# Time-mix with decaying scan, gated projection, layer norm and GELU FFN

A Trainium2 kernel in Tile, and a series of changes to it. Each change is traced through the code, then its result is given.

The kernel walks blocks of 512 tokens, and within a block it steps over sixteen FFN units `n` while the time-mix work of the same and the next block is woven between them. TensorE forms split products in PSUM: 32-bit weights are held as high and low terms, FFN weights scaled by `WS` with the low term in float16. VectorE and ScalarE evacuate the sums, run the decay scan and the normalisations, and GpSimd computes all but the first of the reciprocal deviations. SBUF is divided between the pool `wide`, most of it the 62 slots of tag `q`, and the pool `const`; many split weights are kept in DRAM and reloaded for later blocks. Dependencies between tiles order the engines, and `tc.manual_schedule` keeps the written order on the engines it lists.

## The inputs

The reference program's inputs, by name, type and shape:

~~~text
L0_attn_x: float32 [4, 1024, 512]
L0_attn_time_mix_k: float32 [512]
L0_attn_time_mix_r: float32 [512]
L0_attn_Wk: float32 [704, 512]
L0_attn_Wr: float32 [704, 512]
L0_attn_Wv: float32 [512, 704]
L0_attn_time_decay: float32 [704]
L0_attn_ln_gamma: float32 [512]
L0_attn_ln_beta: float32 [512]
L0_ffn_W0: float32 [2048, 512]
L0_ffn_bias0: float32 [2048]
L0_ffn_W1: float32 [512, 2048]
L0_ffn_bias1: float32 [512]
~~~

## The kernel

This version passes the check below.

~~~python
from collections import defaultdict
from contextlib import ExitStack
from functools import partial
import concourse.bass as bass
import concourse.tile as tile
from concourse import mybir
from concourse.masks import make_identity
from concourse._compat import with_exitstack
F16 = mybir.dt.float16
F32 = mybir.dt.float32
F32R = mybir.dt.float32r
I32 = mybir.dt.int32
AF = mybir.ActivationFunctionType
ALU = mybir.AluOpType
P = 128
EPS = 1e-5
@with_exitstack
def time_mix_and_gelu_ffn(
    ctx: ExitStack,
    tc: tile.TileContext,
    x: bass.AP,
    mix_k: bass.AP,
    mix_r: bass.AP,
    wkT: bass.AP,
    wrT: bass.AP,
    wvT: bass.AP,
    decay: bass.AP,
    gamma: bass.AP,
    beta: bass.AP,
    w0T: bass.AP,
    bias0: bass.AP,
    w1T: bass.AP,
    bias1: bass.AP,
    out: bass.AP,
):
    nc = tc.nc
    B, T, C = x.shape
    HID = wkT.shape[1]
    N = w0T.shape[1]
    TB = 512
    NS = TB // P
    NC = C // P
    NN = N // P
    Q = 32
    QS = 62
    RAW_OUT = 1
    WV_FIRST = {0: 12, 1: 13, 2: 15, 3: 15, 5: 15}
    S = 4096.0
    WS = 4096.0
    MASK = -4096
    OWN = dict(tag="q", bufs=QS)
    NF = HID // P
    H0 = NF * P
    HF = P // 2
    assert HID - H0 == HF and TB == C
    blocks = [(b, t) for b in range(B) for t in range(0, T, TB)]
    LAST = len(blocks) - 1
    def pool(name, bufs, **kw):
        return ctx.enter_context(tc.tile_pool(name=name, bufs=bufs, **kw))
    wide = pool("wide", 1)
    const = pool("const", 1)
    ps_mm = pool("ps_mm", 4, space=bass.MemoryType.PSUM)
    ps_e = pool("ps_e", 4, space=bass.MemoryType.PSUM)
    dram = pool("dram", 1, space=bass.MemoryType.DRAM)
    def part(name, dtype=F32R, tag="q", bufs=QS):
        return wide.tile([P, TB], dtype, tag=tag, name=name, bufs=bufs)
    def pair(name):
        both = wide.tile([P, 2, TB], F16, tag="q", name=name, bufs=QS)
        return both[:, 0, :], both[:, 1, :]
    def temp(name):
        return const.tile([P, TB], F32, tag="s", name=name, bufs=6)
    def small(shape, tag, name, bufs=2):
        return const.tile(shape, F32, tag=tag, name=name, bufs=bufs)
    def bank(name):
        return ps_mm.tile([P, TB], F32, tag="mm", name=name)
    def tokens_of(i, s):
        b, t0 = blocks[i]
        return b, slice(t0 + s * P, t0 + (s + 1) * P)
    def load_x(i, name, amid=()):
        xs = const.tile([P, NS, C], F32, tag="x", name=f"{name}_{i}")
        for s in range(NS):
            for load in amid[s : s + 1]:
                load()
            b, rows = tokens_of(i, s)
            if i == 0 and s == 0 and name == "x":
                half = C // 2
                nc.scalar.dma_start(xs[:, s, half:], x[b, rows, half:])
                nc.sync.dma_start(xs[:, s, :half], x[b, rows, :half])
            else:
                nc.sync.dma_start(xs[:, s, :], x[b, rows, :])
        return xs
    FIRST = 3
    sources = (wkT, wrT)
    raw_w, made = {}, set()
    def load_raw(kind, h):
        w = part(f"w{'kr'[kind]}_{h}", F32)
        raw_w[kind, h] = w.rearrange("p (c k) -> p c k", c=NC)
        src = sources[kind].rearrange("(c p) k -> p c k", p=P)
        nc.sync.dma_start(raw_w[kind, h], src[:, :, h * P : (h + 1) * P])
    ident = part("ident", F32)[:, :P]
    make_identity(nc, ident)
    nhalf = const.tile([P, NS], F32, name="nhalf")
    nc.vector.memset(nhalf, -0.5)
    eps_sb = const.tile([P, 1], F32, name="eps_sb")
    nc.vector.memset(eps_sb, EPS)
    mix_rows = part("mix_rows", F32)[: 2 * NC, :P]
    mix_sb = const.tile([P, 2 * NC], F32, name="mix_sb")
    rest_sb = const.tile([P, 2 * NC], F32, name="rest_sb")
    mk_sb, mr_sb = mix_sb[:, :NC], mix_sb[:, NC:]
    ND = NF + 1
    late_rows = part("late_rows", F32)[: ND + NN, :P]
    nc.gpsimd.memset(late_rows[:, HF:], 0.0)
    late_sb = const.tile([P, ND + NN], F32, name="late_sb")
    w_sb, b0_sb = late_sb[:, :ND], late_sb[:, ND:]
    def rows_of(ap):
        return ap.rearrange("(c p) -> c p", p=P)
    def load_late_rows():
        nc.sync.dma_start(late_rows[:NF], rows_of(decay[:H0]))
        nc.sync.dma_start(
            late_rows[NF:ND, :HF], decay[H0:].rearrange("(c p) -> c p", p=HF)
        )
        nc.sync.dma_start(late_rows[ND:], rows_of(bias0))
    def load_mix_rows():
        nc.scalar.dma_start(mix_rows[:NC], rows_of(mix_k))
        nc.scalar.dma_start(mix_rows[NC:], rows_of(mix_r))
    with tc.manual_schedule(engines={nc.sync.engine, nc.scalar.engine}):
        x_now = load_x(
            0,
            "x",
            (
                lambda: None,
                load_mix_rows,
                lambda: [load_raw(0, h) for h in range(FIRST)],
                load_late_rows,
            ),
        )
        for h in range(FIRST):
            load_raw(1, h)
    raw_half = part("raw_half", F32).rearrange("p (two c k) -> p two c k", two=2, c=NC)
    gamma_sb = const.tile([P, C], F32, name="gamma_sb")
    beta_sb = const.tile([P, C], F32, name="beta_sb")
    b1_sb = const.tile([P, C], F32, name="b1_sb")
    wv_raw, wv = {}, {}
    def load_late_constants():
        for h in range(NF + 1):
            wv_raw[h] = part(f"wvraw_{h}", F32)
        for h in range(NF):
            nc.sync.dma_start(wv_raw[h], wvT[h * P : (h + 1) * P, :])
        for half in range(2):
            nc.sync.dma_start(wv_raw[NF][half * HF : (half + 1) * HF], wvT[H0:, :])
        nc.sync.dma_start(gamma_sb, gamma.partition_broadcast(P))
        nc.sync.dma_start(beta_sb, beta.partition_broadcast(P))
        nc.sync.dma_start(b1_sb, bias1.partition_broadcast(P))
    def split(hi, lo, raw):
        nc.scalar.activation(hi, raw, AF.Copy, scale=WS)
        nc.vector.scalar_tensor_tensor(lo, raw, WS, hi.bitcast(F32), ALU.mult, ALU.subtract)
    G = TB // P
    w0h, w0l, w0ls, w0l_pairs = {}, {}, {}, {}
    w0l_dram = [dram.tile([P, G, NC, P], F16, name=f"w0d_{g}") for g in range(NN // G)]
    w0_raw = {}
    def load_w0(g, c, **home):
        w0_raw[c, g] = raw = part(f"w0raw_{g}_{c}", F32, **home)
        nc.sync.dma_start(raw, w0T[c * P : (c + 1) * P, g * TB : (g + 1) * TB])
    def split_w0(g, c):
        if c % 2 == 0:
            w0l_pairs[g] = pair(f"w0l_{c}_{g}")
        w0h[c, g], w0l[c, g] = part(f"w0h_{c}_{g}"), w0l_pairs[g][c % 2]
        split(w0h[c, g], w0l[c, g], w0_raw.pop((c, g)))
    def store_w0l(g):
        for c in range(NC):
            terms = w0l[c, g].rearrange("p (n k) -> p n k", k=P)
            stores.append((w0l_dram[g][:, :, c, :], terms))
    def load_w0l(i, n):
        if i > 1 or i == 1 and n >= G:
            w0ls[i, n] = part(f"w0l_{i}_{n}", F16, tag="w0l", bufs=2)
            g, k = divmod(n, G)
            src = w0l_dram[g][:, k].rearrange("p c k -> p (c k)")
            nc.sync.dma_start(w0ls[i, n], src)
    w1_dram = [
        [dram.tile([P, C], dtype, name=f"w1d_{n}_{p}") for p, dtype in enumerate((F32R, F16))]
        for n in range(NN)
    ]
    w1_raw = {}
    stores, late_stores = [], []
    def store_weights():
        while stores:
            nc.sync.dma_start(*stores.pop(0))
    def load_w1_raw(n):
        w1_raw[n] = part(f"w1raw_{n}", F32)
        nc.sync.dma_start(w1_raw[n], w1T[n * P : (n + 1) * P, :])
    def as_stored(ap, p):
        return ap.bitcast(F32) if p == 0 else ap
    def load_w1(i, n):
        name = f"w1_{i}_{n}"
        if i == LAST and n >= NN - 2:
            w1 = [part(f"{name}_0"), pair(f"{name}_1")[0]]
        else:
            w1 = [
                part(f"{name}_0", tag="w1", bufs=2),
                part(f"{name}_1", F16, tag="w1l", bufs=2),
            ]
        if i == 0:
            split(*w1, w1_raw.pop(n))
        for p in range(2):
            sbuf, kept = as_stored(w1[p], p), as_stored(w1_dram[n][p], p)
            if i == 0:
                stores.append((kept, sbuf))
            else:
                nc.sync.dma_start(sbuf, kept)
        return w1
    kr_dram = {
        (kind, h): [dram.tile([P, TB], F32R, name=f"krd_{kind}_{h}_{p}") for p in range(3)]
        for kind in range(2)
        for h in range(NF)
    }
    half_w = [part(f"half_w_{kind}", tag="half", bufs=2) for kind in range(2)]
    half_w = [w.rearrange("p (c two k) -> p c two k", c=NC, two=2) for w in half_w]
    def truncated(raw, name, home=None):
        u = (home or temp)(name)
        nc.vector.tensor_scalar(u.bitcast(I32), raw.bitcast(I32), MASK, None, ALU.bitwise_and)
        return u
    begun = {}
    def begin_kr(kind, h, home):
        raw = raw_w[kind, h].rearrange("p c k -> p (c k)")
        u = truncated(raw, f"wu_{kind}_{h}", home)
        d = home(f"wd_{kind}_{h}")
        nc.vector.tensor_sub(d, raw, u)
        return u, d
    def split_kr(block, kind, h, **home):
        made.add((kind, h))
        name = f"{kind}_{h}"
        u, d = begun.pop((kind, h), None) or begin_kr(kind, h, temp)
        home = home or dict(tag="kr", bufs=6)
        terms = [part(f"wt_{name}_{p}", **home) for p in range(3)]
        nc.scalar.copy(terms[0], u)
        nc.scalar.activation(terms[1], d, AF.Copy, scale=S)
        nc.vector.scalar_tensor_tensor(terms[2], d, -S, u, ALU.mult, ALU.add)
        later = late_stores if (kind, h) == (1, NF - 1) else stores
        for p in range(3):
            later.append((kr_dram[kind, h][p].bitcast(F32), terms[p].bitcast(F32)))
        return [t.rearrange("p (c k) -> p c k", c=NC) for t in terms]
    def split_half():
        u = truncated(raw_half.rearrange("p two c k -> p (two c k)"), "half_u")
        u = u.rearrange("p (two c k) -> p two c k", two=2, c=NC)
        for kind in range(2):
            nc.scalar.copy(half_w[kind][:, :, 0, :], u[:, kind])
            nc.vector.tensor_sub(half_w[kind][:, :, 1, :], raw_half[:, kind], u[:, kind])
    def split_wv(h):
        raw = wv_raw[h]
        u = truncated(raw, f"vu_{h}")
        d = temp(f"vd_{h}")
        nc.vector.tensor_sub(d, raw, u)
        if h < NF:
            wv[h] = [part(f"wv_{h}_{p}") for p in range(3)]
            nc.scalar.copy(wv[h][0], u)
            nc.scalar.activation(wv[h][1], d, AF.Copy, scale=S)
            nc.vector.scalar_tensor_tensor(wv[h][2], d, -S, u, ALU.mult, ALU.add)
        else:
            wv[h] = [part(f"wv_{h}_{p}") for p in range(2)]
            for p, (top, low) in enumerate(((u, d), (d, u))):
                nc.scalar.activation(wv[h][p][:HF], top[:HF], AF.Copy, scale=-S)
                nc.scalar.activation(wv[h][p][HF:], low[HF:], AF.Copy, scale=-S)
    def load_kr(j, kind, h):
        terms = [part(f"kr_{j}_{kind}_{h}_{p}", tag="kr", bufs=6) for p in range(3)]
        for p in range(3):
            nc.sync.dma_start(terms[p].bitcast(F32), kr_dram[kind, h][p].bitcast(F32))
        return [t.rearrange("p (c k) -> p c k", c=NC) for t in terms]
    def split_x(raw, name):
        u = truncated(raw, f"u{name}")
        h, l, m = (part(f"{p}{name}") for p in "hlm")
        nc.scalar.copy(h, u)
        yield
        nc.vector.tensor_sub(l, raw, u)
        yield
        nc.vector.scalar_tensor_tensor(m, l.bitcast(F32), -S, u, ALU.mult, ALU.add)
        return h, l, m
    xnT = const.tile([P, NC, TB + 1], F32, name="xnT")
    last = const.tile([P, NC, 1], F32, name="last")
    carry = const.tile([P, NF + 1], F32, name="carry")
    def rstd_of(var, name):
        n = var.shape[1]
        r = small([P, n], f"rstd{n}", name)
        nc.gpsimd.tensor_scalar_add(r, var, EPS)
        nc.gpsimd.tensor_tensor(r, r, nhalf[:, :n], ALU.pow)
        return r
    def stats_of(mv, s, src, name):
        st6 = small([P, 6], "st6", name)
        nc.vector.bn_stats(st6, src)
        nc.vector.bn_aggr(mv[:, s, :], st6)
    def normalize(dst, src, mean, rstd):
        nc.vector.tensor_scalar(dst, src, mean, rstd, ALU.subtract, ALU.mult)
    norm = {}
    def norm_stats(i, xs, *ss):
        if 0 in ss:
            norm[i] = small([P, NS, 2], "mv", f"mvx_{i}")
        for s in ss:
            stats_of(norm[i], s, xs[:, s, :], f"stx_{i}_{s}")
        if NS - 1 in ss:
            norm[i] = norm[i], rstd_of(norm[i][:, :, 1], f"rx_{i}")
    def norm_apply(i, xs):
        mv, rstd = norm.pop(i)
        for s in range(NS):
            normalize(xs[:, s, :], xs[:, s, :], mv[:, s, 0:1], rstd[:, s : s + 1])
    def transposed(xn, first=0, end=(P // Q) ** 2):
        src = xn.rearrange("p s (c i a) -> p s c i a", c=NC, a=Q)
        dst = xnT[:, :, 1:].rearrange("p c (s j b) -> p s c j b", s=NS, b=Q)
        for k in range(first, end):
            j, i = divmod(k, P // Q)
            nc.vector.transpose(
                dst[i * Q : (i + 1) * Q, :, :, j, :],
                src[j * Q : (j + 1) * Q, :, :, i, :],
            )
    x16s, xks, xrs = {}, {}, {}
    def half_tile(name):
        return const.tile([P, TB], F16, tag="h16", name=name, bufs=2 * NC)
    def x16_tile(i, c):
        return half_tile(f"x16_{i}_{c}")
    def x16(i, c):
        x16s[i, c] = x16_tile(i, c)
        nc.scalar.copy(x16s[i, c], xnT[:, c, 1:])
    parts_now = {}
    def scaled_now(i, c):
        parts_now[i, c] = [temp(f"x{k}_{i}_{c}") for k in "kr"]
        for kind, dst in enumerate(parts_now[i, c]):
            j = kind * NC + c
            nc.scalar.activation(
                dst, xnT[:, c, 1:], AF.Identity, scale=rest_sb[:, j : j + 1]
            )
    def mixed(i, c):
        t0 = blocks[i][1]
        prior, now = xnT[:, c, :TB], xnT[:, c, 1:]
        if t0 > 0:
            nc.gpsimd.tensor_copy(xnT[:, c, 0:1], last[:, c, :])
        else:
            nc.vector.tensor_copy(xnT[:, c, 0:1], now[:, 0:2][:, 1:2])
        if t0 + TB < T:
            nc.gpsimd.tensor_copy(last[:, c, :], xnT[:, c, TB : TB + 1])
        xk, xr = parts_now.pop((i, c))
        nc.vector.scalar_tensor_tensor(
            xk, prior, mk_sb[:, c : c + 1], xk, ALU.mult, ALU.add
        )
        yield
        nc.vector.scalar_tensor_tensor(
            prior, prior, mr_sb[:, c : c + 1], xr, ALU.mult, ALU.add
        )
        xks[i, c], xrs[i, c] = xk, prior
    def split_xk(i, c):
        xks[i, c] = yield from split_x(xks[i, c], f"k_{i}_{c}")
    def split_xr(i, c):
        xrs[i, c] = yield from split_x(xrs[i, c], f"r_{i}_{c}")
    def ffn_input(i):
        xf = [
            (part(f"xf_{i}_{c}", tag="xf", bufs=4), x16s.pop((i, c))) for c in range(NC)
        ]
        for wide_x, half_x in xf:
            nc.scalar.copy(wide_x, half_x)
        return xf
    def product(dst, w, src, c):
        return nc.tensor.matmul(dst, w[:, c, :], src, start=(c == 0), stop=(c == NC - 1))
    def first_inputs(xs, behind):
        pts = [ps_e.tile([P, TB], F32, tag="pe", name=f"pt_0_{c}") for c in range(NC)]
        idle = bank("idle")
        mix_t, late_t = idle[:, P : P + 2 * NC], idle[:, 2 * P : 2 * P + ND + NN]
        mv = small([P, NS, 2], "mv", "mvx_0")
        dev = small([P, NS], f"rstd{NS}", "rx_0")
        rstds = {}
        for c in range(NC):
            xks[0, c] = part(f"xk_0_{c}", F32)
            xrs[0, c] = part(f"xr_0_{c}", F32)
        zeros = nc.const_aps.tensor(0.0, (P, P), F32)
        def busy(n):
            for _ in range(n):
                nc.tensor.matmul(idle[:, :P], zeros, zeros, start=True, stop=True)
        def stats(s):
            stats_of(mv, s, xs[:, s, :], f"stx_0_{s}")
            rstds[s] = rstd_of(mv[:, s, 1:], f"rx_0_{s}")
        def first_stats():
            halves = small([P, 2, 6], "st12", "stx_0_0")
            six = small([P, 6], "st6", "stx_0_1")
            rstds[0] = dev[:, :1]
            for half in range(2):
                cols = slice(half * C // 2, (half + 1) * C // 2)
                nc.vector.bn_stats(halves[:, half, :], xs[:, 0, cols])
            nc.vector.bn_aggr(mv[:, 0, :], halves.rearrange("p h k -> p (h k)"))
            nc.scalar.activation(rstds[0], mv[:, 0, 1:], AF.Sqrt, bias=eps_sb)
            nc.vector.bn_stats(six, xs[:, 1, :])
            nc.vector.reciprocal(rstds[0], rstds[0])
            normalized(0, slice(0, P))
            normalized(0, slice(P, C))
            nc.vector.bn_aggr(mv[:, 1, :], six)
            rstds[1] = rstd_of(mv[:, 1, 1:], "rx_0_1")
        def normalized(s, cols=slice(0, C)):
            normalize(xs[:, s, cols], xs[:, s, cols], mv[:, s, 0:1], rstds[s])
        def turned(s):
            for c in range(NC):
                nc.tensor.transpose(
                    pts[c][:, s * P : (s + 1) * P], xs[:, s, c * P : (c + 1) * P], ident
                )
        def mixed_first(kind, c, a, b):
            src = pts[c]
            dst = (xks, xrs)[kind][0, c]
            scaled_x = dst if kind == 0 else temp(f"ar_0_{c}")
            j = kind * NC + c
            m = mix_sb[:, j : j + 1]
            scaled = nc.scalar.activation(
                scaled_x[:, a:b], src[:, a:b], AF.Identity, scale=rest_sb[:, j : j + 1]
            )
            def add(a, b, before):
                return nc.vector.scalar_tensor_tensor(
                    dst[:, a:b], src[:, before], m, scaled_x[:, a:b], ALU.mult, ALU.add
                )
            if a == 0:
                add(0, 1, slice(1, 2))
                a = 1
            return scaled, add(a, b, slice(a - 1, b - 1))
        def products(c, cols):
            for h, pk in enumerate(pks):
                product(pk[:, cols], raw_w[0, h], xks[0, c][:, cols], c)
        with tc.manual_schedule(
            engines={nc.scalar.engine, nc.vector.engine, nc.tensor.engine}
        ):
            nc.scalar.activation(dev[:, 1:2], eps_sb, AF.Sqrt)
            busy(9)
            nc.tensor.transpose(mix_t, mix_rows, ident[: 2 * NC, : 2 * NC])
            first_stats()
            nc.scalar.copy(mix_sb, mix_t)
            nc.scalar.activation(rest_sb, mix_t, AF.Identity, bias=1.0, scale=-1.0)
            turned(0)
            busy(2)
            pks = [bank(f"pk_0_{h}") for h in range(FIRST)]
            groups = [(0,), (1,), (2, 3), ()]
            for tiles, following in zip(groups, groups[1:]):
                cols = slice(tiles[0] * P, (tiles[-1] + 1) * P)
                for c in range(NC):
                    if c == NC // 2 + (tiles == (0,)):
                        for s in following:
                            normalized(s)
                    mixed_first(0, c, cols.start, cols.stop)
                for c in range(NC):
                    if c == NC - len(following):
                        for s in following:
                            turned(s)
                    products(c, cols)
                if tiles == (0,):
                    stats(2)
                    stats(3)
                elif tiles == (1,):
                    nc.tensor.transpose(late_t, late_rows, ident[: ND + NN, : ND + NN])
            for c in range(NC):
                scaled, added = mixed_first(1, c, 0, TB)
            nc.scalar.copy(late_sb, late_t)
            nc.scalar.activation(w_sb, w_sb, AF.Exp)
            scaled = nc.scalar.activation(w_sb, w_sb, AF.Exp, scale=-1.0)
        behind.enter_context(tc.issue_after(scaled.ins))
        behind.enter_context(tc.issue_after(added.ins))
        def first_x16(c):
            x16s[0, c] = x16_tile(0, c)
            nc.scalar.copy(x16s[0, c], pts[c])
            nc.scalar.copy(last[:, c, :], pts[c][:, TB - 1 :])
        return first_x16, pks
    def finished(*steps):
        for work in steps:
            for _ in work or ():
                pass
    def woven(works, jobs):
        def steps():
            for job in jobs:
                yield from job() or ()
                yield
        others = steps()
        while works:
            next(others, None)
            works = [w for w in works if next(w, works) is None]
        finished(others)
    gs, ghs, ks = {}, {}, {}
    def scanned(j, h, hw, dst, src):
        t0 = blocks[j][1]
        nc.vector.tensor_tensor_scan(
            dst[:hw],
            w_sb[:hw, h : h + 1].to_broadcast([hw, TB]),
            src[:hw],
            0.0 if t0 == 0 else carry[:hw, h : h + 1],
            ALU.mult,
            ALU.add,
        )
        if t0 + TB < T:
            nc.gpsimd.tensor_copy(carry[:hw, h : h + 1], dst[:hw, TB - 1 : TB])
    def state_tile(j, h):
        gs[j, h] = part(f"g_{j}_{h}", F32)
        return gs[j, h]
    def gated(j, h, r):
        g = gs[j, h]
        nc.vector.tensor_mul(g, g, r)
        yield
        if j >= RAW_OUT:
            gs[j, h] = yield from split_x(g, f"g_{j}_{h}")
    def gated_half(j, st, r):
        if j >= RAW_OUT:
            g = temp(f"gh_{j}")
            nc.vector.tensor_mul(g[:HF], st[:HF], r)
            yield
            u, l = temp(f"gu_{j}"), temp(f"gl_{j}")
            nc.vector.tensor_scalar(
                u[:HF].bitcast(I32), g[:HF].bitcast(I32), MASK, None, ALU.bitwise_and
            )
            yield
            ghs[j] = part(f"gh_{j}")
            nc.scalar.copy(ghs[j][:HF], u[:HF])
            nc.vector.tensor_sub(l[:HF], g[:HF], u[:HF])
            nc.scalar.copy(ghs[j][HF:], l[:HF])
            return
        def tokens(ap, odd):
            return ap.rearrange("p (s two t) -> p s two t", two=2, t=P)[:, :, odd, :]
        ghs[j] = part(f"gh_{j}", F32)[:, : NS // 2 * P]
        ghs[j] = ghs[j].rearrange("p (s t) -> p s t", t=P)
        for odd in range(2):
            nc.vector.tensor_mul(
                ghs[j][odd * HF : (odd + 1) * HF], tokens(st[:HF], odd), tokens(r, odd)
            )
            yield
    def raw_k(j, h, pk=None):
        if pk is None:
            pk = bank(f"pk_{j}_{h}")
            for c in range(NC):
                product(pk, raw_w[0, h], xks[j, c], c)
        def after():
            rk = temp(f"rk_{j}_{h}")
            nc.scalar.activation(rk, pk, AF.Relu)
            yield
            scanned(j, h, P, state_tile(j, h), rk)
        return after
    def raw_r(j, h):
        pr = bank(f"pr_{j}_{h}")
        for c in range(NC):
            state["pr"] = product(pr, raw_w[1, h], xrs[j, c], c)
        def after():
            yield from gated(j, h, pr)
        return after
    def raw_halves(j):
        sums = [bank(f"pkr_{j}_{q}") for q in range(2)]
        for c in range(NC):
            for q, sum_ in enumerate(sums):
                rows = slice(q * HF, (q + 1) * HF)
                for out_, kind, src in (
                    (sum_[:HF], 0, xks[j, c]),
                    (sum_[HF:], 1, xrs[j, c]),
                ):
                    nc.tensor.matmul(
                        out_,
                        raw_half[rows, kind, c, :],
                        src[rows],
                        start=(c == 0),
                        stop=(c == NC - 1),
                    )
        def after():
            both = temp(f"kr_{j}")
            nc.scalar.copy(both, sums[0])
            nc.vector.tensor_add(both, both, sums[1])
            rk, st = temp(f"rk_{j}_{NF}"), temp(f"st_{j}_{NF}")
            nc.scalar.activation(rk[:HF], both[:HF], AF.Relu)
            yield
            scanned(j, NF, HF, st, rk)
            yield from gated_half(j, st, both[HF:])
        return after
    def three_pass(j, kind, h):
        xs = xks if kind == 0 else xrs
        w = ks.pop((j, kind, h))
        pa, pb = bank(f"pa_{j}_{kind}_{h}"), bank(f"pb_{j}_{kind}_{h}")
        for c in range(NC):
            for p in range(2):
                nc.tensor.matmul(
                    pa,
                    w[p][:, c, :],
                    xs[j, c][p],
                    start=(c == 0 and p == 0),
                    stop=(c == NC - 1 and p == 1),
                )
        for c in range(NC):
            product(pb, w[2], xs[j, c][2], c)
        def after():
            a, y = temp(f"a_{j}_{kind}_{h}"), temp(f"y_{j}_{kind}_{h}")
            nc.scalar.activation(a, pa, AF.Copy, scale=1.0 + 1.0 / S)
            nc.vector.scalar_tensor_tensor(y, pb, -1.0 / S, a, ALU.mult, ALU.add)
            if kind == 0:
                nc.scalar.activation(y, y, AF.Relu)
                yield
                scanned(j, h, P, state_tile(j, h), y)
            else:
                yield from gated(j, h, y)
        return after
    def half_pass(j, kind):
        xs = xks if kind == 0 else xrs
        w = half_w[kind]
        pa = bank(f"ph_{j}_{kind}")
        for c in range(NC):
            for p in range(2):
                nc.tensor.matmul(
                    pa,
                    w[:, c].rearrange("p two k -> p (two k)"),
                    xs[j, c][p],
                    start=(c == 0 and p == 0),
                    stop=(c == NC - 1 and p == 1),
                )
        def after():
            a, y = temp(f"a_{j}_{kind}_{NF}"), temp(f"y_{j}_{kind}_{NF}")
            nc.scalar.copy(a[:HF], pa[HF:])
            nc.vector.tensor_add(y[:HF], pa[:HF], a[:HF])
            if kind == 0:
                nc.scalar.activation(y[:HF], y[:HF], AF.Relu)
                yield
                ks[j] = temp(f"st_{j}_{NF}")
                scanned(j, NF, HF, ks[j], y)
            else:
                yield from gated_half(j, ks.pop(j), y[:HF])
        return after
    pos, zs = {}, {}
    def out_full(i, s):
        pos[s] = bank(f"po_{i}_{s}")
        for h in range(NF):
            nc.tensor.matmul(
                pos[s],
                gs[i, h][:, s * P : (s + 1) * P],
                wv_raw[h],
                start=(h == 0),
                stop=False,
            )
    def out_halves(i, pair):
        for s in pair:
            rows = slice(s % 2 * HF, (s % 2 + 1) * HF)
            for t in range(0, P, HF):
                nc.tensor.matmul(
                    pos[s][t : t + HF],
                    ghs[i][rows, s // 2, t : t + HF],
                    wv_raw[NF][rows],
                    start=False,
                    stop=True,
                )
    def residual(i, s, po):
        mv = small([P, 1, 2], "mv1", f"mvy_{i}_{s}", 4)
        stats_of(mv, 0, po, f"sty_{i}_{s}")
        rstd = rstd_of(mv[:, :, 1], f"ry_{i}_{s}")
        if i >= RAW_OUT:
            yield
        z = zs[i][:, s, :]
        y = temp(f"o_{i}_{s}") if i < RAW_OUT else po
        nc.vector.scalar_tensor_tensor(
            y, po, mv[:, 0, 0:1], gamma_sb, ALU.subtract, ALU.mult
        )
        yield
        nc.vector.scalar_tensor_tensor(y, y, rstd, beta_sb, ALU.mult, ALU.add)
        nc.vector.tensor_add(z, z, y)
    def out_three_pass(i, s):
        cols = slice(s * P, (s + 1) * P)
        pa, pb = bank(f"oa_{i}_{s}"), bank(f"ob_{i}_{s}")
        for h in range(NF):
            for p in range(2):
                nc.tensor.matmul(
                    pa,
                    gs[i, h][p][:, cols],
                    wv[h][p],
                    start=(h == 0 and p == 0),
                    stop=(h == NF - 1 and p == 1),
                )
        for h in range(NF):
            nc.tensor.matmul(pb, gs[i, h][2][:, cols], wv[h][2], start=(h == 0), stop=False)
        for p in range(2):
            nc.tensor.matmul(pb, ghs[i][:, cols], wv[NF][p], start=False, stop=(p == 1))
        def after():
            a, y = temp(f"oa_{i}_{s}"), temp(f"oy_{i}_{s}")
            nc.scalar.activation(a, pa, AF.Copy, scale=1.0 + 1.0 / S)
            nc.vector.scalar_tensor_tensor(y, pb, -1.0 / S, a, ALU.mult, ALU.add)
            yield
            yield from residual(i, s, y)
        return after
    def out_piece(i, s):
        if i >= RAW_OUT:
            return out_three_pass(i, s)
        out_full(i, s)
        if s % 2 == 0:
            return lambda: iter(())
        pair = (s - 1, s)
        out_halves(i, pair)
        def after():
            rests = [residual(i, s, pos.pop(s)) for s in pair]
            for rest in rests:
                next(rest)
            for rest in rests:
                yield
                finished(rest)
        return after
    def rounded(i, s, sum_, cols=slice(0, C), base=None):
        e16 = half_tile(f"e16_{i}_{s}_{cols.start}")[:, : cols.stop - cols.start]
        base = (b1_sb if base is None else base)[:, cols]
        nc.vector.scalar_tensor_tensor(e16, sum_, 1.0 / WS, base, ALU.mult, ALU.add)
        return e16
    def finish(i, s, e16, cols=slice(0, C), adder=nc.vector, queue=nc.sync):
        z = zs[i][:, s, :]
        b, rows = tokens_of(i, s)
        adder.tensor_tensor(z[:, cols], z[:, cols], e16, ALU.add)
        queue.dma_start(out[b, rows, cols], z[:, cols])
    def up(i, n):
        pd = bank(f"pd_{i}_{n}")
        g, k = divmod(n, G)
        cols = slice(k * P, (k + 1) * P)
        low = w0ls.pop((i, n), None)
        for c in range(NC):
            wl = low[:, c * P : (c + 1) * P] if low is not None else w0l[c, g][:, cols]
            for p, w in enumerate((w0h[c, g][:, cols], wl)):
                nc.tensor.matmul(
                    pd,
                    w,
                    xf[c][p],
                    start=(c == 0 and p == 0),
                    stop=(c == NC - 1 and p == 1),
                )
        def after():
            if i == LAST and n >= NN - 2:
                d, d16 = part(f"d_{i}_{n}"), pair(f"d16_{i}_{n}")[0]
            else:
                d = part(f"d_{i}_{n}", tag="d", bufs=3)
                d16 = part(f"d16_{i}_{n}", F16, tag="d16", bufs=3)
            nc.scalar.activation(
                d16, pd, AF.Gelu, bias=b0_sb[:, n : n + 1], scale=1.0 / WS
            )
            nc.scalar.copy(d, d16)
            return d, d16
        return after
    def down(n, s, d, w1, first=0, end=NN, sum_=None, cols=slice(0, C)):
        for p in range(2):
            nc.tensor.matmul(
                pe[s] if sum_ is None else sum_,
                d[p][:, s * P : (s + 1) * P],
                w1[p][:, cols],
                start=(n == first and p == 0),
                stop=(n == end - 1 and p == 1),
            )
    def end_by_columns(s, chunks, base):
        first = NN - len(chunks)
        for half in range(2):
            cols = slice(half * C // 2, (half + 1) * C // 2)
            sum_ = bank(f"end_{s}_{half}")[:, : C // 2]
            for n, operands in chunks:
                down(n, s, *operands, first=first, sum_=sum_, cols=cols)
            finish(LAST, s, rounded(LAST, s, sum_, cols, base), cols)
    AHEAD = 2
    state = {}
    behind = ExitStack()
    first_x16, pks = first_inputs(x_now, behind)
    with tc.manual_schedule(engines={nc.sync.engine}):
        for c in range(NC):
            load_w0(0, c)
        for n in range(AHEAD + 2):
            load_w1_raw(n)
        for h in range(FIRST, NF):
            load_raw(0, h)
            load_raw(1, h)
        for kind, src in enumerate(sources):
            nc.sync.dma_start(
                raw_half[:, kind], src.rearrange("(c p) k -> p c k", p=P)[:, :, H0:]
            )
        for c in range(NC):
            load_w0(1, c)
        x_next = load_x(1, "x")
        for c in range(NC):
            load_w0(2, c)
    def several(fn, *calls):
        for args in calls:
            fn(*args)
    engines = {e.engine for e in (nc.tensor, nc.vector, nc.scalar, nc.sync)}
    with tc.manual_schedule(engines=engines):
        for kind in range(2):
            begun[kind, 0] = begin_kr(kind, 0, lambda name: part(name, F32))
        first_x16(0)
        for h in range(FIRST):
            finished(raw_k(0, h, pks[h])())
        for c in range(1, NC):
            first_x16(c)
        xf = ffn_input(0)
        finished(raw_r(0, 0)())
        several(split_w0, (0, 0), (0, 1))
        finished(raw_r(0, 1)())
        several(split_w0, (0, 2), (0, 3))
        w1s = [load_w1(0, n) for n in range(AHEAD)]
        gated_last = raw_r(0, 2)
        several(split_w0, (1, 0), (1, 1))
        several(split_kr, (1, 0, 0), (1, 1, 0))
        finished(gated_last())
        waiting = []
        for n in range(AHEAD):
            waiting.append((up(0, n)(), w1s[n]))
            split_w0(1, 2 + n)
        store_weights()
    behind.close()
    followers = []
    e16s = []
    with tc.manual_schedule(engines=engines):
        for i in range(len(blocks)):
            j = i + 1
            tail = 4 if i == LAST else 0
            by_columns = range(NS // 2, NS) if tail else ()
            pieces, bg, early = defaultdict(list), defaultdict(list), defaultdict(list)
            behind_w1 = defaultdict(list)
            def put(n, fn, *args):
                bg[n].append(lambda: fn(*args))
            def fetch_kr(block, kind, h):
                if (kind, h) not in made:
                    ks[block, kind, h] = split_kr(block, kind, h, **OWN)
                else:
                    ks[block, kind, h] = load_kr(block, kind, h)
            def fetch_x():
                state["x"] = load_x(j, "x")
            def fetch_residual():
                zs[i] = load_x(i, "xres")
            def stats(*ss):
                norm_stats(j, state["x"], *ss)
            def turn(first, end):
                transposed(state["x"], first, end)
            full_at = [0, 1, 2, 3, 4, 7, 8, 9, 10, 11]
            half_at, out_at = [5, 6], [12, 13, 14, 15]
            if i == LAST:
                full_at = [0, 1, 2, 2, 3, 4, 5, 6, 7, 8]
                half_at, out_at = [3, 4], [9, 10, 10, 11]
            def piece(n, *work):
                pieces[n].append(work)
            if i == 0:
                state["x"] = x_next
                piece(1, raw_k, i, 3)
                piece(3, raw_r, i, 3)
                piece(5, raw_k, i, 4)
                piece(7, raw_r, i, 4)
                piece(9, raw_halves, i)
                for c in range(NC):
                    put(2 + c - (c == 0), split_w0, 2, c)
                    put(c // 2, load_w0, 3, c)
                    put(5 + c, split_w0, 3, c)
                put(1, stats, *range(NS))
                put(3, lambda: norm_apply(j, state["x"]))
                for n, *which in (
                    (0, 1, 2), (1, 0, 1), (1, 1, 3), (3, 0, 2), (5, 0, 3), (7, 0, 4), (7, 1, 1)
                ):
                    if which in ([1, 2], [1, 3]):
                        behind_w1[n].append(lambda w=which: split_kr(1, *w, **OWN))
                    else:
                        put(n, split_kr, 1, *which)
                put(4, turn, 0, 1)
                put(5, turn, 1, 5)
                put(7, turn, 5, 10)
                put(8, turn, 10, 11)
                put(9, turn, 11, 16)
                put(9, load_late_constants)
                put(12, split_half)
                for g in range(NN // G):
                    put(11 + (g or NN // G), store_w0l, g)
                put(15, store_weights)
                mix_at = (11, 12, 13, 15)
            else:
                order = [(0, h) for h in range(NF)] + [(1, h) for h in range(NF)]
                for k, (kind, h) in enumerate(order):
                    if k == NF:
                        for half in range(2):
                            piece(half_at[half], half_pass, i, half)
                    piece(full_at[k], three_pass, i, kind, h)
                    if (kind, h) not in made:
                        put(1, fetch_kr, i, kind, h)
                    elif k > 1:
                        put(full_at[k - 2], fetch_kr, i, kind, h)
                xr_at = {1: (2, 3, 4, 5), LAST: (1, 2, 2, 3)}.get(i, (2, 2, 3, 3))
                for c, n in enumerate(xr_at):
                    put(n, split_xr, i, c)
                if j <= LAST:
                    put(2, fetch_x)
                    for s in range(NS):
                        put(3 + s // 2 if i == 1 else 4, stats, s)
                    put(5, lambda: norm_apply(j, state["x"]))
                    turns = (4, 4, 4, 4) if i == 1 else (4, 5, 4, 3)
                    for k in range(sum(turns)):
                        unit = next(n for n in range(4) if k < sum(turns[: n + 1]))
                        put(6 + unit, turn, k, k + 1)
                mix_at = (10, 12, 13, 14)
            for s, n in enumerate(out_at):
                piece(n, out_piece, i, s)
            put(11 if j <= LAST else 2, fetch_residual)
            if j <= LAST:
                for c in range(NC):
                    put((10, 10, 11, 12)[c], x16, j, c)
                for c, n in enumerate(mix_at):
                    early[n].append((j, c))
                    put(n, mixed, j, c)
                    put(n + (n == 10), split_xk, j, c)
                for h, n in {0: WV_FIRST, 1: {NF - 1: 11}}.get(i, {}).items():
                    put(n, split_wv, h)
                put(13, fetch_kr, j, 0, 0)
                put(14, fetch_kr, j, 0, 1)
            pe = [ps_e.tile([P, C], F32, tag="pe", name=f"pe_{i}_{s}") for s in range(NS)]
            for n in range(NN):
                ahead = n + AHEAD
                if ahead == NN and j <= LAST:
                    xf = next_xf
                nxt = (i, ahead) if ahead < NN else (j, ahead - NN)
                gelu = up(*nxt) if nxt[0] <= LAST else None
                works = [follow() for follow in followers]
                works = [w for w in works if next(w, works) is None]
                several(scaled_now, *early[n])
                if i == 0 or n == out_at[0] or (n > out_at[0] and i < RAW_OUT):
                    finished(*works)
                    works = []
                followers = []
                if gelu:
                    d = gelu()
                if ahead + 1 == NN and j <= LAST:
                    next_xf = ffn_input(j)
                if n < NN - tail:
                    operands = waiting.pop(0)
                    for s in range(NS):
                        down(n, s, *operands, end=NN - tail if s in by_columns else NN)
                if gelu and i > 0:
                    waiting.append((d, load_w1(*nxt)))
                two_on = (i, ahead + 2) if ahead + 2 < NN else (j, ahead + 2 - NN)
                if two_on[0] <= LAST:
                    load_w0l(*two_on)
                jobs = [
                    lambda s=s: finish(i - 1, s, e16s[s])
                    for s in (2 * n, 2 * n + 1)
                    if s < len(e16s)
                ]
                for work, *args in pieces[n]:
                    followers.append(work(*args))
                if i == 0 and ahead + 2 < NN:
                    load_w1_raw(ahead + 2)
                woven(works, jobs + bg[n])
                if i == 0:
                    waiting.append((d, load_w1(*nxt)))
                    for job in behind_w1[n]:
                        job()
                if (i, n) == (1, 6):
                    stores.extend(late_stores)
                store_weights()
            if not tail:
                e16s = [rounded(i, s, pe[s]) for s in range(NS)]
    finished(*[follow() for follow in followers])
    with tc.manual_schedule(engines={nc.tensor.engine, nc.vector.engine}):
        chunks = list(zip(range(NN - tail, NN), waiting))
        bases = {}
        for s in by_columns:
            bases[s] = temp(f"base_{s}")
            nc.vector.scalar_tensor_tensor(
                bases[s], pe[s], 1.0 / WS, b1_sb, ALU.mult, ALU.add
            )
        for s in range(NS):
            if s in by_columns:
                end_by_columns(s, chunks, bases[s])
                continue
            if s == 0:
                for some in (chunks[:-1], chunks[-1:]):
                    for whole in range(NS):
                        if whole not in by_columns:
                            for n, operands in some:
                                down(n, whole, *operands)
            e16 = rounded(LAST, s, pe[s])
            finish(LAST, s, e16, adder=nc.gpsimd, queue=nc.scalar)
_TRANSPOSED = {"L0_attn_Wk", "L0_attn_Wr", "L0_attn_Wv", "L0_ffn_W0", "L0_ffn_W1"}
_INS = [
    "L0_attn_x",
    "L0_attn_time_mix_k",
    "L0_attn_time_mix_r",
    "L0_attn_Wk",
    "L0_attn_Wr",
    "L0_attn_Wv",
    "L0_attn_time_decay",
    "L0_attn_ln_gamma",
    "L0_attn_ln_beta",
    "L0_ffn_W0",
    "L0_ffn_bias0",
    "L0_ffn_W1",
    "L0_ffn_bias1",
]
def kernel(**inputs):
    import numpy as np
    import concourse.bacc as bacc
    from concourse.bass_utils import run_bass_kernel_spmd
    nc = bacc.Bacc("TRN2", target_bir_lowering=False, num_devices=1)
    arrays, args = {}, []
    for name in _INS:
        a = np.asarray(inputs[name])
        a = np.ascontiguousarray(a.T if name in _TRANSPOSED else a)
        arrays[f"in_{name}"] = a
        args.append(
            nc.dram_tensor(
                f"in_{name}", a.shape, mybir.dt.from_np(a.dtype), kind="ExternalInput"
            ).ap()
        )
    shape = inputs["L0_attn_x"].shape
    args.append(nc.dram_tensor("out", shape, F32, kind="ExternalOutput").ap())
    with tile.TileContext(nc) as tc:
        time_mix_and_gelu_ffn(tc, *args)
    r = run_bass_kernel_spmd(nc, [arrays], core_ids=[0])
    return r.results[0]["out"]
~~~

## The check

Each version is built for the chip and then run in the instruction-level simulator with its race detector on. The run must end, and the outputs must be finite and agree with the reference within bounds. A version can fail by a data race (a PSUM bank conflict among them), a semaphore race, a deadlock, NaN or inf, wrong values, a read of memory that it has not written, or a refusal by the build. The simulator fills memory that was never written with NaN and refuses most reads of bytes that still belong to an earlier tile. Tile gives a tile its slot at its first write; tiles of one tag take their slots in the order in which the code first writes them, while other ready work may be reordered; a deadlock over slots is found when the kernel is built.

## Change 1, to the kernel above

~~~diff
--- before.py
+++ after.py
@@ -46,7 +46,7 @@
     RAW_OUT = 1
     WV_FIRST = {0: 12, 1: 13, 2: 15, 3: 15, 5: 15}
     S = 4096.0
-    WS = 4096.0
+    WS = 65536.0
     MASK = -4096
     OWN = dict(tag="q", bufs=QS)
     NF = HID // P
@@ -172,7 +172,7 @@
             stores.append((w0l_dram[g][:, :, c, :], terms))
     def load_w0l(i, n):
         if i > 1 or i == 1 and n >= G:
-            w0ls[i, n] = part(f"w0l_{i}_{n}", F16, tag="w0l", bufs=2)
+            w0ls[i, n] = part(f"w0l_{i}_{n}", F16, tag="w0l", bufs=3)
             g, k = divmod(n, G)
             src = w0l_dram[g][:, k].rearrange("p c k -> p (c k)")
             nc.sync.dma_start(w0ls[i, n], src)
~~~

The change raises the weight scale `WS` from 4096 to 65536 and gives the tag `w0l`, filled by `load_w0l`, three buffers in place of two. Two things are to be checked: whether the low terms that `split` writes in float16 stay within that type's range and precision at the new scale, and whether all tiles of the `wide` and `const` pools together fit in a partition of SBUF.

`split` writes `hi` as `raw` times `WS`, then stores `raw` times `WS` minus `hi` in `lo`. Going from 4096 to 65536 is a factor of 2^4, so both terms gain four in exponent and lose no precision. With the eleven fraction bits that `MASK = -4096` leaves to the other terms, `lo` stays below 32 times the weight; passing float16's 65504 would take a weight above 2000. The scale holds.

A `[P, TB]` tile takes 2 KiB per partition in 32 bits and 1 KiB in float16. `wide` holds `q` 62 × 2 = 124, `kr` 12, `xf` 8, `d` 6, `w1` 4, `half` 4, `d16` 3, `w1l` 2 and now `w0l` 3: 166 KiB. `const` holds `s` 12, `x` 8, `h16` 8, the three broadcast rows 6, and `xnT` 4 × 513 × 4 bytes, or 8 KiB and 16 bytes: over 42 KiB before the small tiles.

The Trainium skill, "SBUF — State Buffer", gives 224 − 16 = 208 KiB usable. `wide` is opened first and leaves at most 42, so `const` cannot be placed.

Verdict: the build refuses it.

Result: the version was refused by the build.

~~~text
ValueError: Not enough space for pool "const" with 42.8125 kb per partition, max_allocated=0 in MemoryType.SB. There was 41.84375 kb per partition left
  Pool allocated at kernel.py:59
  line 995, in kernel: time_mix_and_gelu_ffn(tc, *args)
~~~

## Change 2, to the kernel above

~~~diff
--- before.py
+++ after.py
@@ -46,7 +46,7 @@
     RAW_OUT = 1
     WV_FIRST = {0: 12, 1: 13, 2: 15, 3: 15, 5: 15}
     S = 4096.0
-    WS = 4096.0
+    WS = 65536.0
     MASK = -4096
     OWN = dict(tag="q", bufs=QS)
     NF = HID // P
~~~

The change raises `WS`, the factor by which `split` scales the FFN weights, from 4096 to 65536. Two things are to be checked: whether the residuals that `split` writes to its float16 `lo` tiles stay finite and accurate at that scale, and whether every reader of `pd`, `pe` and the `end_` sums divides by the same `WS` before using the values.

`split` writes `hi`, an F32R tile, as `raw` times `WS`, and `lo` as `raw` times `WS` minus `hi`. Both 4096 and 65536 are powers of two, so each term is 16 times larger with no fewer significant bits. With the eleven fraction bits that `MASK = -4096` leaves elsewhere, `lo` is below 32 times the weight, so under 65504 for weights below 2000. Small residuals move up, away from float16's subnormals, so precision does not fall.

`split` runs in `split_w0` and, for `i == 0`, in `load_w1`; later blocks keep `w0h` or reload stored terms, so each weight carries `WS` once. `pd` has one reader, the `AF.Gelu` activation with `scale=1.0 / WS`, so `d` and `d16` are unscaled. `pe[s]` is read by `rounded` and by the `bases[s]` instruction, and the `end_` sums by `rounded`. Each multiplies by `1.0 / WS` before adding an unscaled base. The factor cancels exactly everywhere, and PSUM accumulates in FP32, so the larger sums lose nothing.

Verdict: it passes the check.

Result: the version passed the check.

## Change 3, on top of change 2

~~~diff
--- before.py
+++ after.py
@@ -312,9 +312,9 @@
             )
     x16s, xks, xrs = {}, {}, {}
     def half_tile(name):
-        return const.tile([P, TB], F16, tag="h16", name=name, bufs=2 * NC)
+        return const.tile([P, TB], F16, tag="h16", name=name, bufs=NS)
     def x16_tile(i, c):
-        return half_tile(f"x16_{i}_{c}")
+        return const.tile([P, TB], F16, tag="x16", name=f"x16_{i}_{c}", bufs=2 * NC)
     def x16(i, c):
         x16s[i, c] = x16_tile(i, c)
         nc.scalar.copy(x16s[i, c], xnT[:, c, 1:])
~~~

The change moves the `x16` tiles from tag `h16` to a tag `x16` of their own with `2 * NC` buffers, and leaves `h16` with `NS` buffers for the `e16` tiles. Two things are to be checked: whether `NS` slots of `h16` cover all `e16` tiles live at once, the column halves in `end_by_columns` included, and whether SBUF holds both tags beside the other tiles.

`e16s` receives `NS` = 4 tiles after the sixteen units of a block. The next block's `finish` jobs read two at `n = 0` and two at `n = 1`, long before the next four are written. After the last block come six tiles: one each for `s` 0 and 1, and two column halves each for `s` 2 and 3. Every one is followed by its own `finish`, so the fifth tile waits only on a reader issued before it. Four slots of `h16` suffice.

A `[P, TB]` tile takes 2 KiB per partition in 32 bits and 1 KiB in float16. `wide` holds `q` 124, `kr` 12, `xf` 8, `d` 6, `w1` 4, `half` 4, `d16` 3, `w1l` 2 and `w0l` 2: 165 KiB. `const` now holds `s` 12, `x` 8, `h16` 4, `x16` 8, the three broadcast rows 6 and `xnT` just over 8: more than 46 KiB.

Together they pass 211 KiB, where "SBUF — State Buffer" of the Trainium skill leaves 208. `wide` is opened first, so `const` finds no room.

Verdict: the build refuses it.

Result: the version was refused by the build.

~~~text
ValueError: Not enough space for pool "const" with 46.8125 kb per partition, max_allocated=0 in MemoryType.SB. There was 42.84375 kb per partition left
  Pool allocated at kernel.py:59
  line 995, in kernel: time_mix_and_gelu_ffn(tc, *args)
~~~

## Change 4, on top of change 2

~~~diff
--- before.py
+++ after.py
@@ -690,8 +690,7 @@
         return after
     def rounded(i, s, sum_, cols=slice(0, C), base=None):
         e16 = half_tile(f"e16_{i}_{s}_{cols.start}")[:, : cols.stop - cols.start]
-        base = (b1_sb if base is None else base)[:, cols]
-        nc.vector.scalar_tensor_tensor(e16, sum_, 1.0 / WS, base, ALU.mult, ALU.add)
+        nc.vector.tensor_add(e16, sum_, (b1_sb if base is None else base)[:, cols])
         return e16
     def finish(i, s, e16, cols=slice(0, C), adder=nc.vector, queue=nc.sync):
         z = zs[i][:, s, :]
~~~

The change makes `rounded` add the base to `sum_` with `tensor_add`, where it multiplied `sum_` by `1.0 / WS` and added the base in one instruction. Two things are to be checked: whether `sum_` and the base reach `rounded` in the same scale, `bases[s]` in `end_by_columns` included, and whether the sum fits the float16 tile `e16`.

`load_w1` passes `w1` through `split`, which multiplies it by `WS` = 65536. `down` sums `d` and `d16`, both unscaled after the Gelu's `scale=1.0 / WS`, against those terms, so `pe[s]` holds 65536 times the FFN output before its bias. `b1_sb` is loaded straight from `bias1` and carries no factor. `rounded` now adds the two as they stand, so the scales differ by 65536. In `end_by_columns` the mismatch is repeated: `bases[s]` is already divided by `WS`, while the `end_` sum is not.

`e16` is a float16 tile, whose largest value is 65504. An output of magnitude 1 now arrives as 65536 and becomes infinite. One tile covers 128 tokens by 512 columns, 65536 outputs, and every one that reaches 1 overflows; the others are about 65536 times too large.

The first tile written is the one for `i = 0`, `s = 0`, when `e16s` is filled after the first block's units. That precedes the mixed bases, which arise only after the last block. Infinities therefore stand in `e16` first.

Verdict: it produces NaN or inf.

Result: the version produced NaN or inf.

~~~text
NonfiniteError: e16_0_0_0_1465 has 14641 nonfinite elements, 22.34039306640625%
~~~

## Change 5, to the kernel above

~~~diff
--- before.py
+++ after.py
@@ -162,9 +162,7 @@
         w0_raw[c, g] = raw = part(f"w0raw_{g}_{c}", F32, **home)
         nc.sync.dma_start(raw, w0T[c * P : (c + 1) * P, g * TB : (g + 1) * TB])
     def split_w0(g, c):
-        if c % 2 == 0:
-            w0l_pairs[g] = pair(f"w0l_{c}_{g}")
-        w0h[c, g], w0l[c, g] = part(f"w0h_{c}_{g}"), w0l_pairs[g][c % 2]
+        w0h[c, g], w0l[c, g] = part(f"w0h_{c}_{g}"), part(f"w0l_{c}_{g}")
         split(w0h[c, g], w0l[c, g], w0_raw.pop((c, g)))
     def store_w0l(g):
         for c in range(NC):
~~~

The change has `split_w0` allocate each `w0l[c, g]` as its own `part` tile of the default type, where two float16 terms shared one `pair` tile. Two things are to be checked: whether the element type of `w0l[c, g]` suits both the store to `w0l_dram` and the matmul against `xf[c][1]` in `up`, and whether the `QS` slots of tag `q` cover the tiles then live.

`part` has the default `dtype=F32R`, so each `w0l[c, g]` is now a float32r tile; `pair` gave float16. `ffn_input` makes `xf[c]` as an F32R tile followed by the float16 `x16`, so that each weight term meets a partner of its own type. In `up`, `low` is `None` for `i = 0`, because `load_w0l` fills `w0ls` only for later blocks, and `wl` becomes `w0l[c, g][:, cols]`. At `p = 1` the matmul therefore joins a float32r `lhsT` with a float16 `rhs`. A matmul with a 32-bit operand needs the other in the same type, so the build rejects it.

The store is a second fault: `w0l_dram` is F16 and `store_weights` uses `nc.sync`, while the Trainium skill, "DMA: Bandwidth & Descriptors", allows a cast only from GpSimd. `store_w0l` is first called at unit 12 of block 0, whereas `up(0, 0)` is traced before the block loop.

For the slots, sixteen terms take sixteen of `q` instead of eight. Slots are assigned when the traced program is scheduled, and tracing ends in `up(0, 0)`.

Verdict: the build refuses it.

Result: the version was refused by the build.

~~~text
AssertionError: matmul: lhsT has dtype dt.float32r and rhs dt.float16; when either input is float32 or float32r both must have the same dtype (the compiler back end fails NEFF generation with NCC_IBIR034 "Mixing of 32-bit and non-32-bit Matmult inputs not supported"); tensor_copy one operand into a tile of the other's dtype
  line 993, in kernel: time_mix_and_gelu_ffn(tc, *args)
  line 788, in time_mix_and_gelu_ffn: waiting.append((up(0, n)(), w1s[n]))
  line 707, in up: nc.tensor.matmul(
~~~
